# A change to a kernel

A Trainium2 kernel in raw Bass. Each change is traced through the code before it is run; then its result is given, and at the end why.

## The inputs

From the reference program:

~~~python
kernel_name = 'mk_adj_preln_d2_adj_r2_20bb8a'
~~~

The reference program's inputs, by name, type and shape:

~~~text
x: float32 [8, 1024, 128]
adj: float32 [1024, 1024]
L0_gnn_Ws: float32 [3, 128, 128]
L0_gnn_bias: float32 [128]
L1_gnn_weight_1: float32 [128, 128, 7]
~~~

## The kernel

This version passes the check below. Parts that the changes do not touch are left out, as marked.

~~~python
from contextlib import ExitStack
import concourse.bass as bass
from concourse import mybir
F32 = mybir.dt.float32
F16 = mybir.dt.float16
BF16 = mybir.dt.bfloat16
I32 = mybir.dt.int32
ALU = mybir.AluOpType
ACT = mybir.ActivationFunctionType
AX = mybir.AxisListType
ABSMAX = bass.bass_isa.ReduceOp.absmax
P = 128
EXPONENT = 0x7F800000
TINY = 2.0 ** -100
PART = 2.0 ** 14
H_SCALE = 2.0 ** 11
EPS = 1e-5
def build(nc, x, adj_t, w0, bias, w1, out):
    T2, _, HC = x.shape
    M = T2 // 2
    N = M * P
    F = bias.shape[0]
    HB = HC // F
    NB = [3, 4]
    DIAG = N + P
    J1 = 2 * M
    LOADS = M // 2
    BOUND = PART / (F * 2)
    adj_pairs = adj_t.rearrange("(i k p) m -> i p k m", p=P, k=2)
    x_pairs = x.rearrange("(i k) p n -> i p k n", k=2)
    with ExitStack() as ctx:
        def sb(name, shape, dt=F32):
            return ctx.enter_context(nc.sbuf_tensor(name, shape, dt))
        def sem(name):
            return ctx.enter_context(nc.semaphore(name))
        G = sb("G", [P, 3, 2 * M, HC])
        work = sb("work", [P, 4 * N])
        stage = [work[:, h * 2 * N:(h + 1) * 2 * N].rearrange("p (k m) -> p k m", k=2) for h in range(2)]
# ... lines 39 to 42 left out
        ATh_all = sb("ATh", [P, M * DIAG], F16)
        ATl_all = sb("ATl", [P, M * DIAG], F16)
        ATh, ATl = (t[:, 0:M * N].rearrange("p (k m) -> p k m", k=M) for t in (ATh_all, ATl_all))
        ATh_diag, ATl_diag = (t[:, :].rearrange("p (k m) -> p k m", m=DIAG)[:, :, 0:P]
                              for t in (ATh_all, ATl_all))
        ADh = sb("ADh", [P, M, P], F16)
        ADl = sb("ADl", [P, M, P], F16)
# ... lines 50 to 52 left out
        w0_in = sb("w0_in", [P, 3, F])
# ... lines 54 to 58 left out
        offdiag = sb("offdiag", [P, P], F16)
        bias_b = sb("bias_b", [P, F])
        deg_sb = Zl[1][0:1, 0:2 * N // HC, :].rearrange("p m n -> p (m n)").bitcast(F32)
# ... lines 62 to 69 left out
        asum = [sb(f"asum{h}", [P, 2]) for h in range(2)]
        ascale = [sb(f"ascale{h}", [P, 2]) for h in range(2)]
# ... lines 72 to 92 left out
        pw = sb("pw", [P, 16, 6])
        psA = ctx.enter_context(nc.psum_tensor("psA", [P, 2, 512], F32))
        psT = ctx.enter_context(nc.psum_tensor("psT", [P, 2, 512], F32))
        psW = ctx.enter_context(nc.psum_tensor("psW", [P, HB, 512], F32))
        deg_row = [psA[0:1, v, :] for v in range(2)]
# ... lines 98 to 105 left out
        S = {n: sem(n) for n in names}
# ... lines 107 to 112 left out
        def tile(j, t):
            return G[:, j, t, :]
        def by_batch(ap):
            return ap.rearrange("p (b f) -> p b f", f=F)
        def two_batches(ap, e):
            return by_batch(ap)[:, 2 * e:2 * e + 2, :]
        TARGET = [1, 0, 2, 1, 0]
        SOURCE = {0: 2, 2: 1, 3: 1, 6: 2, 7: 2, 8: 1, 9: 1}
        SPLIT_NO = {0: 0, 2: 1, 3: 2, 6: 3, 7: 4, 8: 5, 9: 6}
        block = ctx.enter_context(nc.Block())
        @block.sync
        def _(sp):
            sp.dma_start(w0_in[:, :, :], w0.rearrange("k i o -> i k o")).then_inc(w_in0, 16)
            def load_x(i):
                if i >= 2:
                    sp.wait_ge(x_in[i % 2], 16 * (i // 2))
                sp.dma_start(G[:, 0, 2 * i:2 * i + 2, :], x_pairs[i]).then_inc(x_in[i % 2], 16)
            def load_adj(i):
                if i >= 2:
                    sp.wait_ge(at_lo, 2 * (i - 1))
                sp.dma_start(stage[i % 2], adj_pairs[i]).then_inc(adj_in[i % 2], 16)
            load_x(0)
            load_adj(0)
            sp.dma_start(bias_b[:, :], bias.partition_broadcast(P)).then_inc(bias_in, 16)
            load_x(1)
            load_adj(1)
            load_x(2)
            for i in range(2, LOADS):
                load_x(i + 1)
                load_adj(i)
            for i in range(LOADS + 1, 2 * LOADS):
                load_x(i)
            sp.dma_start(w1_in[:, :, :], w1.rearrange("k i o -> i k o")).then_inc(w_in1, 16)
            with sp.Fori(0, 2 * M) as t:
                sp.wait_ge(bank_free, t + 8 * M + 3)
                sp.dma_start(out[t], tile(0, t)).then_inc(out_done, 16)
            sp.wait_ge(out_done, 16 * 2 * M)
        @block.gpsimd
        def _(pool):
            nc.gpsimd.memset(ident[:, :], 0.0).then_inc(consts, 1)
            nc.gpsimd.memset(offdiag[:, :], 1.0).then_inc(consts, 1)
            nc.gpsimd.memset(one[:, :], 1.0).then_inc(consts, 1)
            pool.wait_ge(consts, 3)
            for t, v in ((ident, 1.0), (offdiag, 0.0)):
                nc.gpsimd.affine_select(out=t[:, :], in_=t[:, :], compare_op=ALU.not_equal, fill=v, base=0,
                                        pattern=[[-1, P]], channel_multiplier=1).then_inc(consts, 1)
            pool.wait_ge(w_max, 1)
            nc.gpsimd.partition_all_reduce(wgmax[:, 0:1], wmax[:, 0:1], P, ABSMAX).then_inc(w_gmax, 1)
            pool.wait_ge(consts, 5)
            pool.wait_ge(bias_in, 16)
            def add_bias(t):
                pool.wait_ge(xn_done, t + 1)
                pool.nop(nofuse=True)
                nc.gpsimd.tensor_tensor(by_batch(tile(0, t)), by_batch(tile(0, t)),
                                        bias_b[:, :].unsqueeze(1).broadcast_to([P, HB, F]), ALU.add).then_inc(bias_added, 1)
            with pool.Fori(0, LOADS) as i:
                add_bias(2 * i)
                add_bias(2 * i + 1)
                for v in range(2):
                    k = 2 * i + v
                    for at, ad, ready in ((ATh_diag, ADh, at_hi), (ATl_diag, ADl, at_lo)):
                        pool.wait_ge(ready, k + 1)
                        nc.gpsimd.tensor_copy(ad[:, k, :], at[:, k, :]).then_inc(ad_copied, 1)
                    pool.wait_ge(ad_copied, 2 * k + 2)
                    pool.nop(nofuse=True)
                    for at in (ATh_diag, ATl_diag):
                        last = nc.gpsimd.tensor_tensor(at[:, k, :], at[:, k, :], offdiag[:, :], ALU.mult)
                    last.then_inc(at_masked, 1)
            for v in range(2):
                add_bias(M + v)
            pool.wait_ge(f_max, 1)
            for i in range(2):
                nc.gpsimd.partition_all_reduce(fgmax[:, i:i + 1], fmax[:, i:i + 1], P, ABSMAX).then_inc(f_gmax, 1)
            with pool.Fori(M + 2, 2 * M) as t:
                add_bias(t)
            pool.wait_ge(w_max, 2)
            nc.gpsimd.partition_all_reduce(wgmax[:, 1:2], wmax[:, 1:2], P, ABSMAX).then_inc(w_gmax, 1)
            for n, q in enumerate(q for q in SPLIT_NO if q):
                pool.wait_ge(half_max, n + 1)
                c = q % 2
                nc.gpsimd.partition_all_reduce(hgmax[:, c:c + 1], hmax[:, c:c + 1], P, ABSMAX).then_inc(half_gmax, 1)
        @block.scalar
        def _(act):
            def deviation(call, v):
                act.wait_ge(ln_var, call + 1)
                nc.scalar.activation(sd[:, v, :], var[:, v, :], ACT.Sqrt).then_inc(ln_sd, 1)
            def normalise(tiles):
                for t, u in tiles:
                    for b in range(HB):
                        last = nc.scalar.activation(xn[u][:, b * F:(b + 1) * F], tile(0, t)[:, b * F:(b + 1) * F],
                                                    ACT.Identity, scale=rstd[:, u, b:b + 1], bias=shift[:, u, b:b + 1])
                    last.then_inc(xn_done, 1)
            def transposed_hi(j, u):
                act.wait_ge(xT_done, j + 1)
                nc.scalar.activation(hTh[u][:, :], psT[:, u, :], ACT.Relu).then_inc(hT_hi, 1)
            def columns(j, t, layer, z=None, m=None, halves=(0, 1)):
                k = NB[layer] - 1
                addends = slice(F, (k if z is not None else k + 1) * F)
                for e in halves:
                    act.wait_ge(hw_done, 2 * j + e + 1)
                    if z is not None:
                        nc.scalar.activation(two_batches(Zh[z][:, m, :], e), psW[:, 2 * e:2 * e + 2, k * F:(k + 1) * F],
                                             ACT.Copy, scale=zw[:, layer, bass.ds(m, 1)])
                    ps = psW[:, 2 * e:2 * e + 2, addends].rearrange("p b (k f) -> p k b f", f=F)
                    to = G[:, 1:1 + ps.shape[1], t, 2 * e * F:2 * (e + 1) * F].rearrange("p k (b f) -> p k b f", f=F)
                    nc.scalar.activation(to, ps, ACT.Copy, scale=wback[:, layer:layer + 1]).then_inc(cols_done, 1)
            def weights_hi(layer):
                act.wait_ge(w_scale, layer + 1)
                nc.scalar.activation(Wh[layer][:, :], wcat[layer][:, 0:NB[layer], :].rearrange("p k o -> p (k o)"),
                                     ACT.Copy, scale=wscale[:, layer:layer + 1]).then_inc(w_hi, 1)
            def split_hi_tile(q, m):
                c = q % 2
                scale = zscale0[:, :] if q == 0 else zscale[:, c, :]
                nc.scalar.activation(Zh[q % 3][:, m, :], tile(SOURCE[q], m + c * M), ACT.Copy,
                                     scale=scale[:, bass.ds(m, 1)]).then_inc(z_hi, 1)
            def split_hi(q):
                act.wait_ge(scale_ready, SPLIT_NO[q] + 1)
                if q == 0:
                    for m in range(M):
                        split_hi_tile(q, m)
                else:
                    with act.Fori(0, M) as m:
                        split_hi_tile(q, m)
            def column_sums(r):
                act.wait_ge(adj_in[r % 2], 16 * (r // 2 + 1))
                for v in range(2):
                    last = nc.scalar.activation(junk[v], stage[r % 2][:, v, :], ACT.Abs, accum_out=asum[r % 2][:, v:v + 1])
                last.then_inc(a_sum, 1)
            def adjacency_hi(r):
                act.wait_ge(a_scale, r + 1)
                for v in range(2):
                    nc.scalar.activation(ATh[:, 2 * r + v, :], stage[r % 2][:, v, :], ACT.Copy,
                                         scale=ascale[r % 2][:, v:v + 1]).then_inc(at_hi, 1)
            deviation(0, slice(0, 2))
            column_sums(0)
            act.wait_ge(ln_shift, 1)
            normalise([(0, 0)])
            weights_hi(0)
            normalise([(1, 1)])
            deviation(1, slice(0, 2))
            for r in range(2 * LOADS + 1):
                def finish(v):
                    if r:
                        z, m = (1, 2 * (r - 1) + v - M) if r > LOADS else (None, None)
                        columns(2 * (r - 1) + v, 2 * (r - 1) + v, 0, z, m)
                def transposed(v):
                    if r < 2 * LOADS:
                        transposed_hi(2 * r + v, v)
                def normalise_next(v):
                    if r < 2 * LOADS - 1:
                        if v == 0:
                            act.wait_ge(ln_shift, r + 2)
                        normalise([(2 * (r + 1) + v, v)])
                finish(0)
                transposed(0)
                if r == 0:
                    transposed(1)
                    adjacency_hi(0)
                normalise_next(0)
                if r == LOADS:
                    act.wait_ge(degrees, LOADS)
                    nc.scalar.copy(deg_sb[0:1, 512:2 * 512], deg_row[1]).then_inc(deg_copied, 1)
                finish(1)
                if r:
                    transposed(1)
                if r == LOADS:
                    act.wait_ge(dinv_step, 1)
                    nc.scalar.activation(root[:, :], root_in[:, :], ACT.Sqrt).then_inc(dinv_step, 1)
                normalise_next(1)
                if r < 2 * LOADS - 2:
                    deviation(r + 2, slice(0, 2))
                if 0 < r < LOADS:
                    adjacency_hi(r)
                if r < LOADS - 1:
                    column_sums(r + 1)
                if r == LOADS:
                    split_hi(0)
                    act.wait_ge(f_scaled, 1)
            weights_hi(1)
            split_hi(2)
            def follow(c, m, u, last=False):
                j = m - 1 + J1 + c * M
                finished = (j, m - 1 + c * M, 1, (4 + c) % 3, m - 1)
                transposed_hi(j, 1 - u)
                deviation(j + 1 - J1 + 2 * LOADS, u)
                columns(*finished, halves=(0,))
                act.wait_ge(ln_shift, j + 1 - J1 + 2 * LOADS + 1)
                normalise([(m + c * M, u)])
                if c == 1 and last:
# ... lines 302 to 328 left out
                split_hi(q)
        @block.tensor
        def _(pe):
            def products(q, m, bank, ks, arriving=False, first=0, final=M - 1):
                zh, zl = Zh[q % 3], Zl[q % 3]
                for k in ks:
                    if arriving:
                        pe.wait_ge(z_lo, k + 1)
                    for a, z in ((ATh, zh), (ATh, zl), (ATl, zh)):
                        last = nc.tensor.matmul(psA[:, bank, :], a[:, k, bass.ts(m, P)], z[:, k, :],
                                                start=(k == first and z is zh and a is ATh),
                                                stop=(k == final and a is ATl))
                if ks[-1] == final:
                    last.then_inc(mm_done, 1)
            def chain_transpose(j, u):
                pe.wait_ge(xn_done, j + 1)
                pe.wait_ge(hT_lo, j + 1)
                for b in range(HB):
                    last = nc.tensor.transpose(psT[:, u, b * F:(b + 1) * F], xn[u][:, b * F:(b + 1) * F], ident[:, :])
                last.then_inc(xT_done, 1)
            def chain_weights(j, u, layer, halves=(0, 1)):
                pe.wait_ge(hT_hi, j + 1)
                n = NB[layer] * F
                for e in halves:
                    pe.wait_ge(psW_free, 2 * j + e + 1)
                    for b in (2 * e, 2 * e + 1):
                        for w in (Wh, Wl):
                            nc.tensor.matmul(psW[:, b, 0:n], hTh[u][:, b * F:(b + 1) * F], w[layer][:, :],
                                             start=(w is Wh), stop=False)
                    pe.wait_ge(hT_lo, j + 3)
                    for b in (2 * e, 2 * e + 1):
                        last = nc.tensor.matmul(psW[:, b, 0:n], hTl[u][:, b * F:(b + 1) * F], Wh[layer][:, :],
                                                start=False, stop=True)
                    last.then_inc(hw_done, 1)
            def slot(q, m, bank):
                pe.wait_ge(bank_free, m + q * M + 1)
                products(q, m, bank, range(M))
            def slot_with_chain(q, m, bank, j, u, last_tile=None):
                pe.wait_ge(bank_free, m + q * M + 1)
                products(q, m, bank, range(M - 2))
                chain_transpose(j, u)
                products(q, m, bank, range(M - 2, M - 1))
                if last_tile is not None:
                    pe.wait_ge(z_lo, last_tile)
                products(q, m, bank, range(M - 1, M))
                chain_weights(j, u, 1)
            pe.wait_ge(consts, 5)
            def pair_transpose(r):
                for v in range(2):
                    chain_transpose(2 * r + v, v)
            def pair_degrees(r):
                for k in (2 * r, 2 * r + 1):
                    pe.wait_ge(at_masked, k + 1)
                    for a in (ATh, ATl):
                        for n in range(2):
                            last = nc.tensor.matmul(deg_row[n], abackb[:, k:k + 1], a[:, k, n * 512:(n + 1) * 512],
                                                    start=(k == 0 and a is ATh), stop=(k == M - 1 and a is ATl))
                last.then_inc(degrees, 1)
            for r in range(LOADS):
                pair_transpose(r)
                if r:
                    chain_weights(2 * r - 1, 1, 0)
                else:
                    pe.wait_ge(w_lo, 1)
                chain_weights(2 * r, 0, 0)
                if r:
                    pair_degrees(r - 1)
            pair_transpose(LOADS)
            chain_weights(M - 1, 1, 0, halves=(0,))
            pair_degrees(LOADS - 1)
            chain_weights(M - 1, 1, 0, halves=(1,))
            pe.wait_ge(deg_copied, 2)
            for m in range(M):
                last = nc.tensor.matmul(deg_ps[:, m:m + 1], deg_sb[0:1, m * P:(m + 1) * P], one[0:1, :], start=True, stop=True)
            last.then_inc(deg_ready, 1)
            chain_weights(M, 0, 0)
            pair_transpose(LOADS + 1)
            pe.wait_ge(deg_read, 3)
            pe.wait_ge(bank_free, 1)
            products(0, 0, 0, range(M), arriving=True)
            for s in range(1, LOADS + 1):
                r = LOADS + s
                if 1 < s < LOADS:
                    pair_transpose(r)
                pe.wait_ge(bank_free, s + 1)
                products(0, s, s % 2, range(M // 2))
                chain_weights(2 * r - 1, 1, 0)
                products(0, s, s % 2, range(M // 2, M))
                if s < LOADS:
                    chain_weights(2 * r, 0, 0)
            for m in range(LOADS + 1, M):
                slot(0, m, m % 2)
            pe.wait_ge(zc_lo, 2 * M)
            with pe.Fori(0, LOADS) as i:
                for u in range(2):
                    slot(1, 2 * i + u, u)
            pe.wait_ge(w_lo, 2)
            for c in range(2):
                q = 2 + c
                z_all = M * (SPLIT_NO[q] + 1)
                if c == 0:
                    pe.wait_ge(z_lo, z_all)
                    slot(q, 0, 0)
                    slot(q, 1, 1)
                    chain_transpose(J1, 0)
                    pe.wait_ge(bank_free, 2 + q * M + 1)
                    products(q, 2, 0, range(2))
                    chain_weights(J1, 0, 1)
# ... lines 437 to 440 left out
                else:
                    pe.wait_ge(z_lo, z_all - 1)
                    slot_with_chain(q, 0, 0, J1 + M - 1, 1, last_tile=z_all)
                    slot_with_chain(q, 1, 1, J1 + M, 0)
# ... lines 445 to 447 left out
                        m = 2 * i + (1 if u else 2)
                        slot_with_chain(q, m, u, m - 1 + J1 + c * M, 1 - u)
                slot_with_chain(q, M - 1, 1, M - 2 + J1 + c * M, 0)
            pe.wait_ge(zc_lo, 4 * M)
            pe.wait_ge(bank_free, 4 * M + 1)
            products(4, 0, 0, range(1, M - 1), first=1, final=0)
            chain_transpose(J1 + 2 * M - 1, 1)
# ... lines 455 to 462 left out
            slot(4, M - 1, 1)
            for q in range(5, 10):
                if q == 5:
                    pe.wait_ge(zc_lo, 6 * M)
                else:
                    pe.wait_ge(z_lo, M * (SPLIT_NO[q] + 1))
                with pe.Fori(0, LOADS) as i:
                    for u in range(2):
                        slot(q, 2 * i + u, u)
        @block.vector
        def _(dve):
            def powers(src, n, w, call):
                t = pw[:, n, :]
                nc.vector.tensor_scalar(t[:, 0:w], src, TINY, None, ALU.max).then_inc(pow2_step, 1)
                dve.wait_ge(pow2_step, 3 * call + 1)
                nc.vector.tensor_scalar(t[:, 2:2 + w].bitcast(I32), t[:, 0:w].bitcast(I32), EXPONENT, None,
                                        ALU.bitwise_and).then_inc(pow2_step, 1)
                dve.wait_ge(pow2_step, 3 * call + 2)
                nc.vector.reciprocal(t[:, 4:4 + w], t[:, 2:2 + w]).then_inc(pow2_step, 1)
                dve.wait_ge(pow2_step, 3 * call + 3)
                return t[:, 2:2 + w], t[:, 4:4 + w]
            CALL = {"w0": 0, "f0": 1 + LOADS, "w1": 2 + LOADS, 2: 3 + LOADS, "f1": 4 + LOADS,
                    3: 5 + LOADS, 6: 6 + LOADS, 7: 7 + LOADS, 8: 8 + LOADS, 9: 9 + LOADS}
            SLOT_OF_PW = {k: n for n, k in enumerate(["a0", "a1", *CALL])}
            def weights_cat(layer):
                return wcat[layer][:, 0:NB[layer], :].rearrange("p k o -> p (k o)")
            def weights_maximum(layer):
                dve.wait_ge(w_combined, 2 * layer + 1)
                if layer == 0:
                    dve.wait_ge(w_combined, 2)
                nc.vector.tensor_reduce(wmax[:, layer:layer + 1], weights_cat(layer), AX.X, ALU.max,
                                        apply_absolute_value=True).then_inc(w_max, 1)
            def weights_scale(layer):
                dve.wait_ge(w_gmax, layer + 1)
                p, rp = powers(wgmax[:, layer:layer + 1], SLOT_OF_PW[f"w{layer}"], 1, CALL[f"w{layer}"])
                nc.vector.tensor_scalar(wback[:, layer:layer + 1], p, 1.0 / (PART * H_SCALE), None, ALU.mult)
                nc.vector.tensor_scalar(wscale[:, layer:layer + 1], rp, PART, None, ALU.mult).then_inc(w_scale, 1)
            def weights_lo(layer):
                dve.wait_ge(w_scale, layer + 1)
                dve.wait_ge(w_hi, layer + 1)
                nc.vector.scalar_tensor_tensor(Wl[layer][:, :], weights_cat(layer), wscale[:, layer:layer + 1],
                                               Wh[layer][:, :], ALU.mult, ALU.subtract).then_inc(w_lo, 1)
# ... lines 505 to 518 left out
            def factors(call, v):
                dve.wait_ge(ln_sd, call + 1)
                nc.vector.reciprocal(r0[:, v, :], sd[:, v, :]).then_inc(ln_r0, 1)
                dve.wait_ge(ln_r0, call + 1)
                nc.vector.tensor_tensor(nt[:, v, :], r0[:, v, :], var[:, v, :], ALU.mult).then_inc(ln_n1, 1)
                dve.wait_ge(ln_n1, call + 1)
                nc.vector.scalar_tensor_tensor(nt2[:, v, :], nt[:, v, :], -0.5 * H_SCALE, r0[:, v, :],
                                               ALU.mult, ALU.mult).then_inc(ln_n2, 1)
                dve.wait_ge(ln_n2, call + 1)
                nc.vector.scalar_tensor_tensor(rstd[:, v, :], nt2[:, v, :], 1.5 * H_SCALE, r0[:, v, :],
                                               ALU.add, ALU.mult).then_inc(ln_rstd, 1)
                dve.wait_ge(ln_rstd, call + 1)
                nc.vector.scalar_tensor_tensor(shift[:, v, :], moments[:, v, :, 0], -1.0, rstd[:, v, :],
                                               ALU.mult, ALU.mult).then_inc(ln_shift, 1)
            def transposed_lo(j, u):
                dve.wait_ge(hT_hi, j + 1)
                nc.vector.scalar_tensor_tensor(hTl[u][:, :], psT[:, u, :], 0.0, hTh[u][:, :],
                                               ALU.max, ALU.subtract).then_inc(hT_lo, 1)
# ... lines 537 to 550 left out
            def evacuate(q, m, bank):
                p, c = q // 2, q % 2
                g = m + q * M
                t = tile(TARGET[p], m + c * M)
                back = alpha0[:, p // 2, :] if p in (0, 2) else alpha[:, c, :]
                dve.wait_ge(mm_done, g + 1)
                nc.vector.scalar_tensor_tensor(t, psA[:, bank, :], back[:, bass.ds(m, 1)], t,
                                               ALU.mult, ALU.add).then_inc(bank_free, 1)
                if p in (0, 2, 3):
                    dve.wait_ge(bank_free, g + 3)
                    nc.vector.tensor_reduce(tmax[:, c, bass.ds(m, 1)], t, AX.X, ALU.max,
                                            apply_absolute_value=True).then_inc(row_max, 1)
# ... lines 563 to 569 left out
            def half_scale(q):
# ... lines 571 to 573 left out
                nc.vector.tensor_scalar(zscale[:, c, :], frow[:, layer, :], rp, PART, ALU.mult,
                                        ALU.mult).then_inc(scale_ready, 1)
                nc.vector.tensor_scalar(zback[:, c:c + 1], pq, 1.0 / PART, None, ALU.mult).then_inc(hm_step, 1)
                dve.wait_ge(hm_step, 2 * n)
                nc.vector.tensor_scalar(alpha[:, c, :], avec[:, layer, :], zback[:, c:c + 1], None, ALU.mult)
                dve.wait_ge(scale_ready, n + 1)
            def split_lo_tile(q, m):
                c = q % 2
                scale = zscale0[:, :] if q == 0 else zscale[:, c, :]
                dve.wait_ge(z_hi, m + M * SPLIT_NO[q] + 1)
                nc.vector.scalar_tensor_tensor(Zl[q % 3][:, m, :], tile(SOURCE[q], m + c * M),
                                               scale[:, bass.ds(m, 1)], Zh[q % 3][:, m, :],
                                               ALU.mult, ALU.subtract).then_inc(z_lo, 1)
            def split_lo(q, first, n):
                if q == 0:
                    for m in range(first, first + n):
                        split_lo_tile(q, m)
                else:
                    with dve.Fori(first, first + n) as m:
                        split_lo_tile(q, m)
            def layer_scale(layer):
                dve.wait_ge(f_gmax, layer + 1)
                wp = pw[:, SLOT_OF_PW[f"w{layer}"], :]
                pf, rpf = powers(fgmax[:, layer:layer + 1], SLOT_OF_PW[f"f{layer}"], 1, CALL[f"f{layer}"])
                f = fb[:, 2 * layer:2 * layer + 1]
                b = fb[:, 2 * layer + 1:2 * layer + 2]
                nc.vector.tensor_scalar(f, rpf, wp[:, 4:5], BOUND, ALU.mult, ALU.mult).then_inc(f_step, 1)
                nc.vector.tensor_scalar(b, pf, wp[:, 2:3], 1.0 / BOUND, ALU.mult, ALU.mult).then_inc(f_step, 1)
                dve.wait_ge(f_step, 2 * layer + 2)
                if layer == 0:
                    nc.vector.tensor_scalar(zscale0[:, :], frow[:, 0, :], f, None, ALU.mult).then_inc(scale_ready, 1)
                nc.vector.tensor_scalar(zw[:, layer, :], frow[:, layer, :], f, wback[:, layer:layer + 1],
                                        ALU.mult, ALU.mult).then_inc(f_scaled, 1)
                nc.vector.tensor_scalar(alpha0[:, layer, :], avec[:, layer, :], b, None, ALU.mult).then_inc(f_scaled, 1)
                dve.wait_ge(f_scaled, 2 * layer + 2)
            nc.vector.memset(avec[:, 1, :], 1.0).then_inc(bank_free, 2)
            nc.vector.memset(tmax[:, :, :], 0.0).then_inc(hT_lo, 2)
            nc.vector.memset(pw[:, 0, :], 0.0).then_inc(psW_free, 2)
            dve.wait_ge(w_in0, 16)
            nc.vector.tensor_tensor(w0_in[:, 0, :], w0_in[:, 0, :], w0_in[:, 2, :], ALU.subtract).then_inc(w_combined, 1)
            nc.vector.tensor_scalar(w0_in[:, 2, :], w0_in[:, 2, :], 2.0, None, ALU.mult).then_inc(w_combined, 1)
            def degree_factors():
                dve.wait_ge(deg_ready, 1)
                nc.vector.tensor_scalar(positive[:, :], deg_ps, 0.0, None, ALU.is_gt).then_inc(deg_read, 1)
                nc.vector.tensor_scalar(root_in[:, :], deg_ps, 0.0, None, ALU.is_le).then_inc(deg_read, 1)
                dve.wait_ge(deg_read, 2)
                nc.vector.tensor_tensor(deg[:, :], positive[:, :], deg_ps, ALU.mult).then_inc(deg_read, 1)
# ... lines 621 to 641 left out
                nc.vector.tensor_scalar(avec[:, 0, :], dinv[:, :], -1.0, None, ALU.mult)
            def pair_statistics(r):
                dve.wait_ge(x_in[r % 2], 16 * (r // 2 + 1))
                statistics(r, [(2 * r, 0), (2 * r + 1, 1)], slice(0, 2))
            def column_scales(r):
                h = r % 2
                dve.wait_ge(a_sum, r + 1)
                p, rp = powers(asum[h][:, :], h, 2, r + 1)
                nc.vector.tensor_scalar(ascale[h][:, :], rp, PART, None, ALU.mult).then_inc(a_scale, 1)
                nc.vector.tensor_scalar(aback[:, 2 * r:2 * r + 2], p, 1.0 / PART, None, ALU.mult)
                nc.vector.tensor_scalar(abackb[:, 2 * r:2 * r + 2], p, 1.0 / PART, None, ALU.mult)
            pair_statistics(0)
            weights_maximum(0)
            factors(0, slice(0, 2))
            weights_scale(0)
            column_scales(0)
            pair_statistics(1)
            weights_lo(0)
            for r in range(2 * LOADS + 1):
                def finish(v):
                    if r:
                        z, m = (1, 2 * (r - 1) + v - M) if r > LOADS else (None, None)
                        first_columns(2 * (r - 1) + v, 2 * (r - 1) + v, 0, z, m)
                def transposed(v):
                    if r < 2 * LOADS:
                        transposed_lo(2 * r + v, v)
                def next_factors(n):
                    if n < 2 * LOADS:
                        dve.wait_ge(xn_done, 2 * n)
                        factors(n, slice(0, 2))
                if r == 0:
                    next_factors(1)
                finish(0)
                transposed(0)
                if r > LOADS:
                    evacuate(0, r - LOADS - 1, (r - LOADS - 1) % 2)
                if r < 2 * LOADS - 2:
                    pair_statistics(r + 2)
                if r == LOADS:
                    dve.wait_ge(degrees, LOADS)
                    nc.vector.tensor_copy(deg_sb[0:1, 0:512], deg_row[0]).then_inc(deg_copied, 1)
                finish(1)
                transposed(1)
                if r == LOADS:
                    degree_factors()
                if r < LOADS:
                    for v in range(2):
                        k = 2 * r + v
                        dve.wait_ge(at_hi, k + 1)
                        nc.vector.scalar_tensor_tensor(ATl[:, k, :], stage[r % 2][:, v, :], ascale[r % 2][:, v:v + 1],
                                                       ATh[:, k, :], ALU.mult, ALU.subtract).then_inc(at_lo, 1)
                        if v == 0:
                            next_factors(r + 2)
                if r < LOADS - 1:
                    column_scales(r + 1)
                if r == LOADS:
                    layer_scale(0)
                    split_lo(0, 0, M)
                if r >= LOADS:
                    next_factors(r + 2)
            dve.wait_ge(w_in1, 16)
            nc.vector.tensor_tensor(w1_in[:, 1:4, :], w1_in[:, 1:4, :], w1_in[:, 4:7, :], ALU.add).then_inc(w_combined, 1)
            weights_maximum(1)
            weights_scale(1)
            weights_lo(1)
            for m in range(LOADS, M):
                evacuate(0, m, m % 2)
            half_maximum(2)
            evacuate(1, 0, 0)
# ... lines 711 to 771 left out
_INS = ["x", "adj", "L0_gnn_Ws", "L0_gnn_bias", "L1_gnn_weight_1"]
def kernel(**inputs):
# ... lines 774 to 779 left out
    B, N, F = a["x"].shape
# ... lines 781 to 784 left out
    for name in _INS:
        v = _np.ascontiguousarray(a[name])
        arrays[f"in_{name}_dram"] = v
        args.append(nc.dram_tensor(f"in_{name}_dram", v.shape, _mybir.dt.from_np(v.dtype), kind="ExternalInput").ap())
    shape = arrays["in_x_dram"].shape
    args.append(nc.dram_tensor("out_0_dram", shape, _mybir.dt.float32, kind="ExternalOutput").ap())
# ... lines 791 to 795 left out
~~~

## The check

Each version is built for the chip and then run in the instruction-level simulator with its race detector on. The run must end, and the outputs must be finite and agree with the reference within bounds. A version can fail by a data race, a semaphore race, a deadlock, NaN or inf, wrong values, a read of memory that it has not written, or a refusal by the build. The simulator fills memory that was never written with NaN and refuses most reads of bytes that still belong to an earlier tile.

## Change 1, to the kernel above

~~~diff
--- before.py
+++ after.py
@@ -25,6 +25,7 @@
     DIAG = N + P
     J1 = 2 * M
     LOADS = M // 2
+    EARLY = 2
     BOUND = PART / (F * 2)
     adj_pairs = adj_t.rearrange("(i k p) m -> i p k m", p=P, k=2)
     x_pairs = x.rearrange("(i k) p n -> i p k n", k=2)
@@ -119,10 +120,13 @@
         TARGET = [1, 0, 2, 1, 0]
         SOURCE = {0: 2, 2: 1, 3: 1, 6: 2, 7: 2, 8: 1, 9: 1}
         SPLIT_NO = {0: 0, 2: 1, 3: 2, 6: 3, 7: 4, 8: 5, 9: 6}
+        def tiles_split(q):
+            return 0 if q == 0 else EARLY + M * (SPLIT_NO[q] - 1)
+        def parts_from_psum(tiles):
+            return 2 * (tiles - EARLY)
         block = ctx.enter_context(nc.Block())
         @block.sync
         def _(sp):
-            sp.dma_start(w0_in[:, :, :], w0.rearrange("k i o -> i k o")).then_inc(w_in0, 16)
             def load_x(i):
                 if i >= 2:
                     sp.wait_ge(x_in[i % 2], 16 * (i // 2))
@@ -131,16 +135,16 @@
                 if i >= 2:
                     sp.wait_ge(at_lo, 2 * (i - 1))
                 sp.dma_start(stage[i % 2], adj_pairs[i]).then_inc(adj_in[i % 2], 16)
+            load_adj(0)
+            sp.dma_start(w0_in[:, :, :], w0.rearrange("k i o -> i k o")).then_inc(w_in0, 16)
             load_x(0)
-            load_adj(0)
+            load_adj(1)
+            load_x(1)
             sp.dma_start(bias_b[:, :], bias.partition_broadcast(P)).then_inc(bias_in, 16)
-            load_x(1)
-            load_adj(1)
             load_x(2)
             for i in range(2, LOADS):
-                load_x(i + 1)
                 load_adj(i)
-            for i in range(LOADS + 1, 2 * LOADS):
+            for i in range(3, 2 * LOADS):
                 load_x(i)
             sp.dma_start(w1_in[:, :, :], w1.rearrange("k i o -> i k o")).then_inc(w_in1, 16)
             with sp.Fori(0, 2 * M) as t:
@@ -165,25 +169,27 @@
                 pool.nop(nofuse=True)
                 nc.gpsimd.tensor_tensor(by_batch(tile(0, t)), by_batch(tile(0, t)),
                                         bias_b[:, :].unsqueeze(1).broadcast_to([P, HB, F]), ALU.add).then_inc(bias_added, 1)
-            with pool.Fori(0, LOADS) as i:
-                add_bias(2 * i)
-                add_bias(2 * i + 1)
-                for v in range(2):
-                    k = 2 * i + v
-                    for at, ad, ready in ((ATh_diag, ADh, at_hi), (ATl_diag, ADl, at_lo)):
-                        pool.wait_ge(ready, k + 1)
-                        nc.gpsimd.tensor_copy(ad[:, k, :], at[:, k, :]).then_inc(ad_copied, 1)
-                    pool.wait_ge(ad_copied, 2 * k + 2)
-                    pool.nop(nofuse=True)
-                    for at in (ATh_diag, ATl_diag):
-                        last = nc.gpsimd.tensor_tensor(at[:, k, :], at[:, k, :], offdiag[:, :], ALU.mult)
-                    last.then_inc(at_masked, 1)
+            def mask(k):
+                for at, ad, ready in ((ATh_diag, ADh, at_hi), (ATl_diag, ADl, at_lo)):
+                    pool.wait_ge(ready, k + 1)
+                    nc.gpsimd.tensor_copy(ad[:, k, :], at[:, k, :]).then_inc(ad_copied, 1)
+                pool.wait_ge(ad_copied, 2 * k + 2)
+                pool.nop(nofuse=True)
+                for at in (ATh_diag, ATl_diag):
+                    last = nc.gpsimd.tensor_tensor(at[:, k, :], at[:, k, :], offdiag[:, :], ALU.mult)
+                last.then_inc(at_masked, 1)
+            with pool.Fori(0, M - 2) as k:
+                mask(k)
             for v in range(2):
-                add_bias(M + v)
+                add_bias(v)
+            for v in range(2):
+                mask(M - 2 + v)
+            for v in range(2):
+                add_bias(2 + v)
             pool.wait_ge(f_max, 1)
             for i in range(2):
                 nc.gpsimd.partition_all_reduce(fgmax[:, i:i + 1], fmax[:, i:i + 1], P, ABSMAX).then_inc(f_gmax, 1)
-            with pool.Fori(M + 2, 2 * M) as t:
+            with pool.Fori(4, 2 * M) as t:
                 add_bias(t)
             pool.wait_ge(w_max, 2)
             nc.gpsimd.partition_all_reduce(wgmax[:, 1:2], wmax[:, 1:2], P, ABSMAX).then_inc(w_gmax, 1)
@@ -227,12 +233,8 @@
                                      scale=scale[:, bass.ds(m, 1)]).then_inc(z_hi, 1)
             def split_hi(q):
                 act.wait_ge(scale_ready, SPLIT_NO[q] + 1)
-                if q == 0:
-                    for m in range(M):
-                        split_hi_tile(q, m)
-                else:
-                    with act.Fori(0, M) as m:
-                        split_hi_tile(q, m)
+                with act.Fori(0, M) as m:
+                    split_hi_tile(q, m)
             def column_sums(r):
                 act.wait_ge(adj_in[r % 2], 16 * (r // 2 + 1))
                 for v in range(2):
@@ -243,18 +245,30 @@
                 for v in range(2):
                     nc.scalar.activation(ATh[:, 2 * r + v, :], stage[r % 2][:, v, :], ACT.Copy,
                                          scale=ascale[r % 2][:, v:v + 1]).then_inc(at_hi, 1)
+            column_sums(0)
+            adjacency_hi(0)
+            column_sums(1)
+            adjacency_hi(1)
             deviation(0, slice(0, 2))
-            column_sums(0)
             act.wait_ge(ln_shift, 1)
             normalise([(0, 0)])
+            column_sums(2)
+            normalise([(1, 1)])
+            adjacency_hi(2)
             weights_hi(0)
-            normalise([(1, 1)])
+            transposed_hi(0, 0)
+            column_sums(3)
+            transposed_hi(1, 1)
             deviation(1, slice(0, 2))
-            for r in range(2 * LOADS + 1):
+            adjacency_hi(3)
+            act.wait_ge(ln_shift, 2)
+            normalise([(2, 0), (3, 1)])
+            deviation(2, slice(0, 2))
+            for r in range(1, 2 * LOADS + 1):
                 def finish(v):
-                    if r:
-                        z, m = (1, 2 * (r - 1) + v - M) if r > LOADS else (None, None)
-                        columns(2 * (r - 1) + v, 2 * (r - 1) + v, 0, z, m)
+                    t = 2 * (r - 1) + v
+                    z, m = (t // M, t % M) if t >= EARLY else (None, None)
+                    columns(t, t, 0, z, m)
                 def transposed(v):
                     if r < 2 * LOADS:
                         transposed_hi(2 * r + v, v)
@@ -263,31 +277,25 @@
                         if v == 0:
                             act.wait_ge(ln_shift, r + 2)
                         normalise([(2 * (r + 1) + v, v)])
+                if r == 2:
+                    act.wait_ge(scale_ready, 1)
+                    for m in range(EARLY):
+                        split_hi_tile(0, m)
+                    act.wait_ge(f_scaled, 1)
                 finish(0)
-                transposed(0)
-                if r == 0:
-                    transposed(1)
-                    adjacency_hi(0)
-                normalise_next(0)
-                if r == LOADS:
+                if r == 1:
                     act.wait_ge(degrees, LOADS)
                     nc.scalar.copy(deg_sb[0:1, 512:2 * 512], deg_row[1]).then_inc(deg_copied, 1)
+                transposed(0)
+                normalise_next(0)
                 finish(1)
-                if r:
-                    transposed(1)
-                if r == LOADS:
+                transposed(1)
+                if r == 1:
                     act.wait_ge(dinv_step, 1)
                     nc.scalar.activation(root[:, :], root_in[:, :], ACT.Sqrt).then_inc(dinv_step, 1)
                 normalise_next(1)
                 if r < 2 * LOADS - 2:
                     deviation(r + 2, slice(0, 2))
-                if 0 < r < LOADS:
-                    adjacency_hi(r)
-                if r < LOADS - 1:
-                    column_sums(r + 1)
-                if r == LOADS:
-                    split_hi(0)
-                    act.wait_ge(f_scaled, 1)
             weights_hi(1)
             split_hi(2)
             def follow(c, m, u, last=False):
@@ -329,11 +337,9 @@
                 split_hi(q)
         @block.tensor
         def _(pe):
-            def products(q, m, bank, ks, arriving=False, first=0, final=M - 1):
+            def products(q, m, bank, ks, first=0, final=M - 1):
                 zh, zl = Zh[q % 3], Zl[q % 3]
                 for k in ks:
-                    if arriving:
-                        pe.wait_ge(z_lo, k + 1)
                     for a, z in ((ATh, zh), (ATh, zl), (ATl, zh)):
                         last = nc.tensor.matmul(psA[:, bank, :], a[:, k, bass.ts(m, P)], z[:, k, :],
                                                 start=(k == first and z is zh and a is ATh),
@@ -384,48 +390,61 @@
                             last = nc.tensor.matmul(deg_row[n], abackb[:, k:k + 1], a[:, k, n * 512:(n + 1) * 512],
                                                     start=(k == 0 and a is ATh), stop=(k == M - 1 and a is ATl))
                 last.then_inc(degrees, 1)
-            for r in range(LOADS):
-                pair_transpose(r)
-                if r:
-                    chain_weights(2 * r - 1, 1, 0)
+            def first_slots(k):
+                if k < EARLY:
+                    pe.wait_ge(z_lo, k + 1)
                 else:
-                    pe.wait_ge(w_lo, 1)
-                chain_weights(2 * r, 0, 0)
-                if r:
-                    pair_degrees(r - 1)
-            pair_transpose(LOADS)
-            chain_weights(M - 1, 1, 0, halves=(0,))
+                    pe.wait_ge(zc_lo, parts_from_psum(k + 1))
+                for m in range(2):
+                    products(0, m, m, range(k, k + 1))
+            pair_transpose(0)
+            pe.wait_ge(w_lo, 1)
+            chain_weights(0, 0, 0)
+            for r in range(LOADS - 1):
+                pair_degrees(r)
+            pair_transpose(1)
+            chain_weights(1, 1, 0, halves=(0,))
             pair_degrees(LOADS - 1)
-            chain_weights(M - 1, 1, 0, halves=(1,))
+            chain_weights(1, 1, 0, halves=(1,))
             pe.wait_ge(deg_copied, 2)
             for m in range(M):
                 last = nc.tensor.matmul(deg_ps[:, m:m + 1], deg_sb[0:1, m * P:(m + 1) * P], one[0:1, :], start=True, stop=True)
             last.then_inc(deg_ready, 1)
-            chain_weights(M, 0, 0)
-            pair_transpose(LOADS + 1)
+            chain_weights(2, 0, 0)
             pe.wait_ge(deg_read, 3)
-            pe.wait_ge(bank_free, 1)
-            products(0, 0, 0, range(M), arriving=True)
-            for s in range(1, LOADS + 1):
-                r = LOADS + s
-                if 1 < s < LOADS:
+            pe.wait_ge(bank_free, 2)
+            for r in range(2, LOADS + 1):
+                pair_transpose(r)
+                if r == 2:
+                    for k in range(EARLY):
+                        first_slots(k)
+                chain_weights(2 * r - 1, 1, 0)
+                first_slots(2 * r - 2)
+                chain_weights(2 * r, 0, 0)
+                if r < LOADS:
+                    first_slots(2 * r - 1)
+            for m in range(2, LOADS + 2):
+                r = LOADS - 1 + m
+                if r < 2 * LOADS:
                     pair_transpose(r)
-                pe.wait_ge(bank_free, s + 1)
-                products(0, s, s % 2, range(M // 2))
+                if m == 2:
+                    first_slots(M - 1)
+                pe.wait_ge(bank_free, m + 1)
+                products(0, m, m % 2, range(M // 2))
                 chain_weights(2 * r - 1, 1, 0)
-                products(0, s, s % 2, range(M // 2, M))
-                if s < LOADS:
+                products(0, m, m % 2, range(M // 2, M))
+                if r < 2 * LOADS:
                     chain_weights(2 * r, 0, 0)
-            for m in range(LOADS + 1, M):
+            for m in range(LOADS + 2, M):
                 slot(0, m, m % 2)
-            pe.wait_ge(zc_lo, 2 * M)
+            pe.wait_ge(zc_lo, parts_from_psum(2 * M))
             with pe.Fori(0, LOADS) as i:
                 for u in range(2):
                     slot(1, 2 * i + u, u)
             pe.wait_ge(w_lo, 2)
             for c in range(2):
                 q = 2 + c
-                z_all = M * (SPLIT_NO[q] + 1)
+                z_all = tiles_split(q) + M
                 if c == 0:
                     pe.wait_ge(z_lo, z_all)
                     slot(q, 0, 0)
@@ -448,7 +467,7 @@
                         m = 2 * i + (1 if u else 2)
                         slot_with_chain(q, m, u, m - 1 + J1 + c * M, 1 - u)
                 slot_with_chain(q, M - 1, 1, M - 2 + J1 + c * M, 0)
-            pe.wait_ge(zc_lo, 4 * M)
+            pe.wait_ge(zc_lo, parts_from_psum(3 * M))
             pe.wait_ge(bank_free, 4 * M + 1)
             products(4, 0, 0, range(1, M - 1), first=1, final=0)
             chain_transpose(J1 + 2 * M - 1, 1)
@@ -463,9 +482,9 @@
             slot(4, M - 1, 1)
             for q in range(5, 10):
                 if q == 5:
-                    pe.wait_ge(zc_lo, 6 * M)
+                    pe.wait_ge(zc_lo, parts_from_psum(4 * M))
                 else:
-                    pe.wait_ge(z_lo, M * (SPLIT_NO[q] + 1))
+                    pe.wait_ge(z_lo, tiles_split(q) + M)
                 with pe.Fori(0, LOADS) as i:
                     for u in range(2):
                         slot(q, 2 * i + u, u)
@@ -481,7 +500,7 @@
                 nc.vector.reciprocal(t[:, 4:4 + w], t[:, 2:2 + w]).then_inc(pow2_step, 1)
                 dve.wait_ge(pow2_step, 3 * call + 3)
                 return t[:, 2:2 + w], t[:, 4:4 + w]
-            CALL = {"w0": 0, "f0": 1 + LOADS, "w1": 2 + LOADS, 2: 3 + LOADS, "f1": 4 + LOADS,
+            CALL = {"w0": 2, "f0": 1 + LOADS, "w1": 2 + LOADS, 2: 3 + LOADS, "f1": 4 + LOADS,
                     3: 5 + LOADS, 6: 6 + LOADS, 7: 7 + LOADS, 8: 8 + LOADS, 9: 9 + LOADS}
             SLOT_OF_PW = {k: n for n, k in enumerate(["a0", "a1", *CALL])}
             def weights_cat(layer):
@@ -580,17 +599,13 @@
             def split_lo_tile(q, m):
                 c = q % 2
                 scale = zscale0[:, :] if q == 0 else zscale[:, c, :]
-                dve.wait_ge(z_hi, m + M * SPLIT_NO[q] + 1)
+                dve.wait_ge(z_hi, m + tiles_split(q) + 1)
                 nc.vector.scalar_tensor_tensor(Zl[q % 3][:, m, :], tile(SOURCE[q], m + c * M),
                                                scale[:, bass.ds(m, 1)], Zh[q % 3][:, m, :],
                                                ALU.mult, ALU.subtract).then_inc(z_lo, 1)
             def split_lo(q, first, n):
-                if q == 0:
-                    for m in range(first, first + n):
-                        split_lo_tile(q, m)
-                else:
-                    with dve.Fori(first, first + n) as m:
-                        split_lo_tile(q, m)
+                with dve.Fori(first, first + n) as m:
+                    split_lo_tile(q, m)
             def layer_scale(layer):
                 dve.wait_ge(f_gmax, layer + 1)
                 wp = pw[:, SLOT_OF_PW[f"w{layer}"], :]
@@ -646,65 +661,75 @@
             def column_scales(r):
                 h = r % 2
                 dve.wait_ge(a_sum, r + 1)
-                p, rp = powers(asum[h][:, :], h, 2, r + 1)
+                p, rp = powers(asum[h][:, :], h, 2, r if r < 2 else r + 1)
                 nc.vector.tensor_scalar(ascale[h][:, :], rp, PART, None, ALU.mult).then_inc(a_scale, 1)
                 nc.vector.tensor_scalar(aback[:, 2 * r:2 * r + 2], p, 1.0 / PART, None, ALU.mult)
                 nc.vector.tensor_scalar(abackb[:, 2 * r:2 * r + 2], p, 1.0 / PART, None, ALU.mult)
+            def adjacency_lo(r):
+                for v in range(2):
+                    k = 2 * r + v
+                    dve.wait_ge(at_hi, k + 1)
+                    nc.vector.scalar_tensor_tensor(ATl[:, k, :], stage[r % 2][:, v, :], ascale[r % 2][:, v:v + 1],
+                                                   ATh[:, k, :], ALU.mult, ALU.subtract).then_inc(at_lo, 1)
+            def next_factors(n):
+                if n < 2 * LOADS:
+                    if n:
+                        dve.wait_ge(xn_done, 2 * n)
+                    factors(n, slice(0, 2))
+            column_scales(0)
+            weights_maximum(0)
+            adjacency_lo(0)
             pair_statistics(0)
-            weights_maximum(0)
-            factors(0, slice(0, 2))
+            column_scales(1)
+            next_factors(0)
+            adjacency_lo(1)
             weights_scale(0)
-            column_scales(0)
             pair_statistics(1)
+            column_scales(2)
+            adjacency_lo(2)
             weights_lo(0)
-            for r in range(2 * LOADS + 1):
+            transposed_lo(0, 0)
+            column_scales(3)
+            transposed_lo(1, 1)
+            next_factors(1)
+            adjacency_lo(3)
+            pair_statistics(2)
+            next_factors(2)
+            for r in range(1, 2 * LOADS + 1):
                 def finish(v):
-                    if r:
-                        z, m = (1, 2 * (r - 1) + v - M) if r > LOADS else (None, None)
-                        first_columns(2 * (r - 1) + v, 2 * (r - 1) + v, 0, z, m)
+                    t = 2 * (r - 1) + v
+                    z, m = (t // M, t % M) if t >= EARLY else (None, None)
+                    first_columns(t, t, 0, z, m)
                 def transposed(v):
                     if r < 2 * LOADS:
                         transposed_lo(2 * r + v, v)
-                def next_factors(n):
-                    if n < 2 * LOADS:
-                        dve.wait_ge(xn_done, 2 * n)
-                        factors(n, slice(0, 2))
-                if r == 0:
-                    next_factors(1)
+                if r == 1:
+                    dve.wait_ge(degrees, LOADS)
+                    nc.vector.tensor_copy(deg_sb[0:1, 0:512], deg_row[0]).then_inc(deg_copied, 1)
                 finish(0)
                 transposed(0)
-                if r > LOADS:
-                    evacuate(0, r - LOADS - 1, (r - LOADS - 1) % 2)
+                if r == LOADS + 1:
+                    for m in range(2):
+                        evacuate(0, m, m)
+                elif r > LOADS + 1:
+                    evacuate(0, r - LOADS, (r - LOADS) % 2)
                 if r < 2 * LOADS - 2:
                     pair_statistics(r + 2)
-                if r == LOADS:
-                    dve.wait_ge(degrees, LOADS)
-                    nc.vector.tensor_copy(deg_sb[0:1, 0:512], deg_row[0]).then_inc(deg_copied, 1)
+                if r == 1:
+                    degree_factors()
                 finish(1)
                 transposed(1)
-                if r == LOADS:
-                    degree_factors()
-                if r < LOADS:
-                    for v in range(2):
-                        k = 2 * r + v
-                        dve.wait_ge(at_hi, k + 1)
-                        nc.vector.scalar_tensor_tensor(ATl[:, k, :], stage[r % 2][:, v, :], ascale[r % 2][:, v:v + 1],
-                                                       ATh[:, k, :], ALU.mult, ALU.subtract).then_inc(at_lo, 1)
-                        if v == 0:
-                            next_factors(r + 2)
-                if r < LOADS - 1:
-                    column_scales(r + 1)
-                if r == LOADS:
+                if r == 1:
                     layer_scale(0)
-                    split_lo(0, 0, M)
-                if r >= LOADS:
-                    next_factors(r + 2)
+                    for m in range(EARLY):
+                        split_lo_tile(0, m)
+                next_factors(r + 2)
             dve.wait_ge(w_in1, 16)
             nc.vector.tensor_tensor(w1_in[:, 1:4, :], w1_in[:, 1:4, :], w1_in[:, 4:7, :], ALU.add).then_inc(w_combined, 1)
             weights_maximum(1)
             weights_scale(1)
             weights_lo(1)
-            for m in range(LOADS, M):
+            for m in range(LOADS + 1, M):
                 evacuate(0, m, m % 2)
             half_maximum(2)
             evacuate(1, 0, 0)
~~~

### Trace

Step 1. Hunks in order.
- Constants and helpers: `EARLY = 2`, `tiles_split`, `parts_from_psum`. These are thresholds for z_hi, z_lo and zc_lo.
- Touches `stage`, adj_in, x_in.
- Pool: `mask(k)` for k=0..5, biases 0 and 1, masks 6 and 7, biases 2 and 3, the f_max reduce, biases 4 to 15. Touches at_masked, ad_copied, bias_added.
- Scalar: column sums and adjacency_hi 0..3 move to the front. The main loop starts at r=1. Two early split tiles come at r=2, and `degrees` is awaited at r=1, after `finish(0)`.
- Tensor: `arriving` goes. `first_slots` fills both psA banks k by k. Degrees follow right after chain 0, and the zc_lo and z_lo thresholds change.
- Vector: `CALL["w0"] = 2`, new powers call numbers, `adjacency_lo`, `next_factors`. The loop starts at r=1, with the `degrees` wait and `deg_sb` copy placed before `finish(0)`, and evacuations are shifted by one.
- Left out, wholly or partly: degree_factors, first_columns, follow, half_maximum, half_scale, kernel, statistics.

Step 2. Sizes. deg_row has two 512-wide banks read as `a[:, k, n*512:(n+1)*512]`, so N=1024, M=8, LOADS=4. F=128, HC=512 and HB=4 fit the psT bank of 512 columns. The loop r runs 1..8.

Step 3. Sync and `stage`. load_adj(2) waits at_lo≥2, which is adjacency_lo(0) complete. That instruction waited at_hi, so adjacency_hi(0) has also read the stage. load_adj(3) waits at_lo≥4. The x loads wait only x_in[i%2]. Does the queue block itself? load_x(2) needs x_in[0]≥16 from load_x(0), issued earlier. No cycle here.

Step 4. Powers counts. Calls in Vector order: a0=0, a1=1, w0=2, a2 → 3, a3 → 4, f0=1+LOADS=5. The waits `3 * call + 1..3` match the running increments. asum[0] is rewritten by column_sums(2), behind adjacency_hi(0)'s a_scale≥1. ascale[0] is rewritten by column_scales(2), behind at_hi 1 and 2. Closed.

Step 5. Vector prologue against Scalar prologue.
- column_scales(0) needs a_sum 1; adjacency_lo(0) needs at_hi 1 and 2.
- factors(0) needs ln_sd 1, from deviation(0), which sits after adjacency_hi(1) and so after a_scale 2; column_scales(1) precedes factors(0).
- weights_scale(0) needs w_gmax 1, which Pool gives before its masks.
- column_scales(2) needs a_sum 3, which needs load_adj(2): met.
- weights_lo(0) needs w_hi 1. transposed_lo(0) needs hT_hi 1, which needs xT_done 1 from PE; PE needs consts 5, xn_done 1 and hT_lo 1, and hT_lo starts at 2 by memset.
- column_scales(3), transposed_lo(1), factors(1) and adjacency_lo(3) follow in the same manner. factors(2) needs xn_done 4 and ln_sd 3, and Scalar gives both before its loop.
The prologue completes.

Step 6. Pool. mask(0..5) needs at_hi and at_lo up to 6. add_bias(0) and (1) need xn_done 1 and 2. mask(6) and (7) need 7 and 8. add_bias(2) and (3) need xn_done 3 and 4. All come from prologues, so at_masked reaches 8 with nothing owed to the main loop. Pool then waits f_max.

Step 7. PE from its start.
- pair_transpose(0): hT_lo thresholds 1 and 2, met by the memset.
- `pe.wait_ge(w_lo, 1)`: met.
- chain_weights(0, 0, 0): `pe.wait_ge(psW_free, 2 * j + e + 1)` asks for 1 and 2. The pw memset `.then_inc(psW_free, 2)` supplies exactly 2. hT_lo≥3 comes from transposed_lo(0). hw_done becomes 2.
- `for r in range(LOADS - 1): pair_degrees(r)` covers r=0,1,2 and needs at_masked 6; degrees becomes 3.
- pair_transpose(1): xn_done 3 and 4, hT_lo 3 and 4, met.
- `chain_weights(1, 1, 0, halves=(0,))`: hT_hi≥2 is met, then psW_free≥2*1+0+1=3.

Step 8. Who raises psW_free from 2 to 3? The printed increments hold only the memset. Scalar's `columns` increments cols_done, `transposed_lo` increments hT_lo, `evacuate` increments bank_free and row_max, and Pool and Sync never touch it. The release of a psW half after layer-0 columns are consumed must therefore sit in Vector's omitted `first_columns`. That body is unseen, but its place in Vector's order is printed. The threshold 3 for j=1 is one more than the initial 2, hence the first half of tile 0: `first_columns(0, 0, 0, ...)`, called by `finish(0)` at r=1.

Step 9. Where does Vector stand then? After next_factors(2) it enters r=1:
`if r == 1: dve.wait_ge(degrees, LOADS)`, the deg_row copy, then `finish(0)`.
It asks for degrees≥4. The fourth increment comes from `pair_degrees(LOADS - 1)`, which PE issues after `chain_weights(1, 1, 0, halves=(0,))`. PE is in that chain, waiting for psW_free≥3. Vector cannot reach first_columns(0) until PE passes, and PE cannot pass until Vector does.

Step 10. Can the cycle open another way? Could PE's pair_degrees(3) go ahead of the wait? The wait precedes it in PE's stream; the Trainium skill lets PE pull only weight loads ahead of matmuls, and the matmuls stay in program order. Could omitted `statistics` give psW_free? It computes moments from x and has no psW half to release at that point, so this reading is not supported. Could Scalar help? Its r=1 runs `finish(0)` first, meets hw_done 1 and 2, raises cols_done, then itself waits degrees≥4.

Step 11. The former order as comparison. At r==LOADS, Vector ran `finish(0)`, `transposed(0)`, and only then `dve.wait_ge(degrees, LOADS)`. PE's half 0 of tile 7 needed psW_free 15, released by first_columns(6) in that `finish(0)`. The dependency was acyclic there; the new hunk places the wait ahead of the release.

Step 12. Remaining places, briefly.
- deg_sb lies in Zl[1] tiles 0..3. Z1 is first written for t≥8, at r=5, after deg_ready.
- parts_from_psum(k+1)=2*(k-1) gives 2 for k=2, consistent with two halves per tile starting at t=2.
- tiles_split(2)=2 matches EARLY split tiles for q=0.
None of these is reached before the stall.

Step 13. Weighing. The PE–Vector cycle (psW_free 3 against degrees 4) is met on every schedule and precedes everything in the main loop. The one inference is that psW_free is released in first_columns, and no printed line offers another source. The forecast is a deadlock at r=1, with Scalar held on degrees and Pool on f_max behind it.

Verdict before the run: it deadlocks (chance of passing: 4 in 100).

### Result

The version failed with a data race.

~~~text
RaceCondition: Single-core race (core 0)
WRITE(pw) without proper synchronization with prior op WRITE(pw) which is DVE instruction #3, but this WRITE is only synchronized with DVE instructions through #0.
Prior Instruction I-3994 : DVE Memset out=[dt.float32@pw_set:[[96, 128], [1, 6]]] mode=Const constant=0  update:S[psW_free]+=2
Current Instruction I-3999 : DVE TensorScalarPtr wait:S[a_sum]>=1 out=[dt.float32@pw_set:[[96, 128], [1, 2]]] in=[dt.float32@asum0_set:[[2, 128], [1, 2]], 0.0000000000000000000000000000007888609052210118] op0=AluOpType.max reverse0=False op1=AluOpType.bypass reverse1=False apply_transpose=False is_tensor_scalar_addr=False is_scalar_tensor_tensor=False is_tensor_tensor_scan=False negate_second_output=False  update:S[pow2_step]++1
~~~

## Trying a fix

Not the stall of Steps 8 and 9. The prior write is `nc.vector.memset(pw[:, 0, :], 0.0)`, DVE instruction #3, with psW_free += 2. The current one, behind a_sum >= 1, is the first `tensor_scalar` of `powers` for `column_scales(0)`, into slot "a0", the same slot 0; it is synchronized only through #0. Formerly `weights_scale(0)` and others, with waits on Vector's own increments, came earlier; the moved `column_scales(0)` meets only the waits on w_in0 and a_sum. A repair can supply a wait for the memset's completion. Waiting for psW_free at 2 counts exactly that increment and leaves the new order alone. The Vector wait for degrees 4 before `finish(0)` is also misplaced: PE's tile 1 asks psW_free 3 first, likely released by `first_columns`. It must follow `finish(0)`.

~~~diff
--- before.py
+++ after.py
@@ -677,4 +677,5 @@
                         dve.wait_ge(xn_done, 2 * n)
                     factors(n, slice(0, 2))
+            dve.wait_ge(psW_free, 2)
             column_scales(0)
             weights_maximum(0)
@@ -704,8 +705,8 @@
                     if r < 2 * LOADS:
                         transposed_lo(2 * r + v, v)
+                finish(0)
                 if r == 1:
                     dve.wait_ge(degrees, LOADS)
                     nc.vector.tensor_copy(deg_sb[0:1, 0:512], deg_row[0]).then_inc(deg_copied, 1)
-                finish(0)
                 transposed(0)
                 if r == LOADS + 1:
~~~

The psW_free wait completes the memset before slot 0 is rewritten; later increments of that semaphore follow it in Vector's order. With `finish(0)` first, PE can obtain psW_free 3, issue the last `pair_degrees` and raise degrees to 4; Scalar already uses this order. The powers, bank_free and zc_lo counts recount correctly. The risk lies in left-out bodies, `first_columns`, `statistics` and buffer aliases, whose waits or storage may not suit the new order. Chance of passing: 66 in 100.

The patched version passed the check.

The run confirms that both edits together pass; it was not made on a chip. The wait for psW_free 2 cures the race for the check and keeps the new order. The `degrees` edit rests on the left-out `first_columns`, and no run tested it alone. "It must follow `finish(0)`" is too strong: `pair_degrees(LOADS - 1)` could instead precede `chain_weights(1, 1, 0, halves=(0,))`, since its `at_masked` 8 comes from the prologues. The edit gives up the earlier `deg_row[0]` copy.

## Why change 1 failed

The deciding rule, from the message, is that the order of Vector's queue alone does not count as synchronization, for two writes as well. Before the change, `weights_maximum(0)` came before `column_scales(0)`; its waits for `w_combined` 1 and 2 are met by Vector instructions later than the memset. The Trainium skill's Vector page reports stale same-engine reads, removed by one intervening op; here two `w0_in` ops and a DMA wait intervene.

On a chip. Only the checker objects to this; by the code and the pages no harm to the result on a chip follows (not run).

The trace in hindsight. Step 4 went wrong. It checked the `pow2_step` counts, `asum` and `ascale`, wrote "Closed", and never asked who last wrote `pw` slot 0. Step 7 cited "the pw memset" only as the source of psW_free = 2. Step 5's "The prologue completes" tested progress, not ordering of writes.

Step 13's forecast and the verdict missed what ended the run: the race falls in Vector's prologue, before the main loop that step 13 ranks.

The cycle of steps 8 to 11 was not run, since the check stopped earlier. It is likely real, given the inferred release in `first_columns`. The patched version does not have it: Vector now calls `finish(0)` before it waits for `degrees`, so PE is not kept from psW_free 3.

To carry over. When a change moves an instruction earlier on Vector, list every earlier write to the bytes it touches, initial memsets included, and check that a wait or an explicit drain between them proves that write complete; the moved-over code may have carried that wait.
